# A change to a kernel

A Trainium2 kernel in raw Bass. Each change is traced through the code before it is run; then its result is given, and at the end why.

## The inputs

From the reference program:

~~~python
kernel_name = 'mk_gnn_preln_d1_gnn_r8_ac0864'
_drawn_inputs = setup_inputs
def setup_inputs(seed: int=0):
    np.random.seed(seed)
    _w = jnp.asarray
    def _rec_inputs():
        import jax
        import jax.numpy as jnp
        _gk = jax.random.key(seed)
        x = -0.0005121 + 1.001 * jax.random.normal(jax.random.fold_in(_gk, 1), (12500, 64), jnp.float32)
        src = jax.random.randint(jax.random.fold_in(_gk, 2), (200000,), 0, 12500, jnp.int32)
        dst = jnp.minimum((12500 * jax.random.uniform(jax.random.fold_in(_gk, 3), (200000,)) ** 2.0).astype(jnp.int32), 99999)
        _o = jnp.argsort(dst, stable=True)
        src = src[_o]
        dst = dst[_o]
        return (x, src, dst)
    x, src, dst = _rec_inputs()
    def _L0_gnn_setup():
        import jax, jax.numpy as jnp
        import numpy as np
        N_NODES = 6250
        N_EDGES = 100000
        D_FEAT = 64
        D_HID = 128
        key = jax.random.key(seed)
        k_hid, k_w1, k_w2, k_src, k_dst = jax.random.split(key, 5)
        hid = jax.random.normal(k_hid, (N_NODES, D_FEAT), dtype=jnp.float32)
        W1 = jax.random.normal(k_w1, (2 * D_FEAT, D_HID), dtype=jnp.float32) * (1.0 / np.sqrt(2 * D_FEAT))
        b1 = jnp.zeros((D_HID,), dtype=jnp.float32)
        W2 = jax.random.normal(k_w2, (D_HID, D_FEAT), dtype=jnp.float32) * (1.0 / np.sqrt(D_HID))
        b2 = jnp.zeros((D_FEAT,), dtype=jnp.float32)
        src_idx = jax.random.randint(k_src, (N_EDGES,), 0, N_NODES, dtype=jnp.int64 if jax.config.jax_enable_x64 else jnp.int32)
        dst_idx = jax.random.randint(k_dst, (N_EDGES,), 0, N_NODES, dtype=jnp.int64 if jax.config.jax_enable_x64 else jnp.int32)
        return {'hid': hid, 'W1': W1, 'b1': b1, 'W2': W2, 'b2': b2, 'src_idx': src_idx, 'dst_idx': dst_idx}
    _L0_gnn_all = _L0_gnn_setup()
    _L0_gnn_in = {k: v for k, v in _L0_gnn_all.items() if k in ('W1', 'b1', 'W2', 'b2')}
    del _L0_gnn_all
    return {'x': x, 'src': src, 'dst': dst, 'L0_gnn_W1': _L0_gnn_in['W1'], 'L0_gnn_b1': _L0_gnn_in['b1'], 'L0_gnn_W2': _L0_gnn_in['W2'], 'L0_gnn_b2': _L0_gnn_in['b2']}
def setup_inputs(seed=0):
    import zlib
    import numpy as np
    out = dict(_drawn_inputs(seed))
    spreads = {'L0_gnn_b1': (0.0, 0.1), 'L0_gnn_b2': (0.0, 0.1)}
    factors = {}
    for name, (base, spread) in spreads.items():
        noise = np.random.default_rng([zlib.crc32(name.encode()), seed]).standard_normal(out[name].shape)
        drawn = base * np.exp(spread * noise) if base else spread * noise
        out[name] = jnp.asarray(drawn.astype(out[name].dtype))
    for name, factor in factors.items():
        out[name] = (out[name] * factor).astype(out[name].dtype)
    return out
~~~

## The kernel

This version passes the check below. Parts that the changes do not touch are left out, as marked.

~~~python
from contextlib import ExitStack
import concourse.bass as bass
from concourse import mybir
F32 = mybir.dt.float32
BF16 = mybir.dt.bfloat16
I32 = mybir.dt.int32
ALU = mybir.AluOpType
ACT = mybir.ActivationFunctionType
AX = mybir.AxisListType
NODES, FEAT, HID, EDGES = 12500, 64, 128, 200000
EPS = 1e-5
NP = 125
NT = NODES // NP
GT = 10
GROUPS = NT // GT
SPLIT = 112
XT = 20
LOADS = NT // XT
GC = GT * FEAT
WIN = 128
QE = 512
QUADS = -(-EDGES // QE)
FULL = EDGES // QE
REST = EDGES - FULL * QE
CHUNKS = -(-EDGES // 128)
QT = -(-QUADS // 128)
RING = 12
PAD = 65535
MOST = NODES // WIN + 2
ACOLS = 12800
LEAD = 9
MEMBERS = 4
BT = 4
BATCHES = NT // BT
STORES = (0, 6, 12, 18, 23, BATCHES)
PLACES = RING * 4 * HID // (BT * FEAT)
POOL_BATCHES = 4
EARLY = 4
LAG = 3
CENTRED, HS, STAGES = 4, 3, 3
def gnn_kernel(nc, x, src, dst, W1, b1, W2, b2, out):
    p_table = nc.dram_tensor("p_table", [NODES, HID], F32).ap()
    q_table = nc.dram_tensor("q_table", [NODES + WIN, HID], F32).ap()
    ctx = ExitStack()
    with ctx:
        def sb(name, shape, dt=F32):
            return ctx.enter_context(nc.sbuf_tensor(name, shape, dt))
        def sem(name):
            return ctx.enter_context(nc.semaphore(name))
        def sems(names):
            return [sem(n) for n in names.split()]
        ident = sb("ident", [128, 128])
# ... lines 53 to 55 left out
        w1 = sb("w1", [128, 2, 2, HID])
        b1_all = sb("b1_all", [NP, HID])
        w2 = sb("w2", [HID, 128])
        b2_all = sb("b2_all", [NP, FEAT])
        xs = sb("xs", [NP, NT, FEAT])
        area = sb("area", [128, ACOLS])
        count = area[0:1, :]
        def of_area(rows, at, k, cols, **dims):
            return area[0:rows, at + k * cols:at + (k + 1) * cols].rearrange("p (a b) -> p a b", **dims)
        hs = [of_area(NP, 0, k, GC, a=GT) for k in range(HS)]
        ht = [of_area(128, HS * GC, n, NP * GT // 2, a=GT // 2) for n in range(GROUPS)]
        stage = [of_area(NP, HS * GC + NT * NP // 2, k, GT * HID, a=GT) for k in range(STAGES)]
        mean = sb("mean", [NP, NT])
        total = sb("total", [NP, NT])
        stats = sb("stats", [NP, 2, 3, GT])
        eps = sb("eps", [NP, 1])
        acc = sb("acc", [128, ACOLS])
        NE = QT * QE
# ... lines 74 to 79 left out
        spans_i = sb("spans_i", [1, QT * 128], I32)
# ... lines 81 to 87 left out
        g = sb("g", [128, RING, 4 * HID])
        qw = sb("qw", [WIN, RING, HID])
        rows = g[:, :, :].rearrange("p k c -> p (k c)")
        b2_any = rows[0:NP, :].rearrange("p (b t f) -> p b t f", t=BT, f=FEAT)
        centred = [rows[0:NP, k * GC:(k + 1) * GC].rearrange("p (t f) -> p t f", t=GT) for k in range(CENTRED)]
        windows_of = g[0:1, 1, :].bitcast(I32)
        member = sb("member", [128, MEMBERS, 4, WIN])
# ... lines 95 to 97 left out
        spread = sb("spread", [WIN, 2, 4, 128])
        z = sb("z", [128, 2, 4 * HID])
        r = sb("r", [128, 2, 4 * HID])
        count_t = sb("count_t", [NP, NT])
        most, inverse, any_edge = mean, total, b1_all[:, 0:NT]
        zeros = spread[:, 1, 3, :]
        real = r[:, 0, :]
        bank = [ctx.enter_context(nc.psum_tensor(f"bank{i}", [128, 512], F32)) for i in range(8)]
        z_bank, u_bank, t_bank = bank[0:2], bank[2:4], [bank[4 + k][:, :].bitcast(BF16) for k in (0, 1)]
        c_bank = bank[6:8]
        h_bank, rows_bank = bank[0:2], [bank[2:5], bank[5:8]]
        rows_ready, rows_in, rows_used, w_loaded, m_made, m_copied, m_turned, m_spread, q_spread, z_made, r_made, \
            u_made, u_added, item_done, all_added = sems(
                "rows_ready rows_in rows_used w_loaded m_made m_copied m_turned m_spread q_spread z_made r_made "
                "u_made u_added item_done all_added")
        high_done, real_done, span_done, span_psum, span_done_i, widest_done, windows_shifted, windows_counted = sems(
            "high_done real_done span_done span_psum span_done_i widest_done windows_shifted windows_counted")
        eps_there = sem("eps_there")
        consts, pads, w1_zero, zeroed, w_in, b1_in, w2_in, b2_in, src_in, dst_in, q_pad = sems(
            "consts pads w1_zero zeroed w_in b1_in w2_in b2_in src_in dst_in q_pad")
# ... lines 118 to 124 left out
        all_out = [32 * len(range(k, GROUPS, STAGES)) for k in range(STAGES)]
        q_all_out = [32 * len(range((k - GROUPS) % STAGES, GROUPS, STAGES)) for k in range(STAGES)]
        u_zero, count_zero = sems("u_zero count_zero")
        idx_ready, member_done, member16_done, t_psum, c_psum, spread_done, zq_done, z_done, r_done, u_psum, u_done, \
            c_done = sems("idx_ready member_done member16_done t_psum c_psum spread_done zq_done z_done r_done u_psum "
                          "u_done c_done")
        gathered = [sem(f"gathered{k}") for k in range(RING)]
        window_in = [sem(f"window_in{k}") for k in range(RING)]
        count_in, any_done, most_done, inverse_done, b2_first, b2_scaled, b2_added, o_psum, res_done, out_done = sems(
            "count_in any_done most_done inverse_done b2_first b2_scaled b2_added o_psum res_done out_done")
        block = ctx.enter_context(nc.Block())
        x_v = x.rearrange("(p t) f -> p t f", t=NT)
        out_v = out.rearrange("(p t) f -> p t f", t=NT)
        p_v = p_table.rearrange("(p t) h -> p t h", t=NT)
        q_v = q_table[0:NODES, :].rearrange("(p t) h -> p t h", t=NT)
        def columns_of(table, t):
            return table[:, QE * t:QE * (t + 1)].rearrange("e (q c) -> e c q", c=4)
# ... lines 142 to 145 left out
        def rounds(eng, first, last, step):
            whole = (last - first) // RING
            with eng.Fori(0, whole) as i:
                for j in range(first, first + RING):
                    step(i * RING + j, j % RING, i + j // RING)
            for n in range(first + whole * RING, last):
                step(n, n % RING, n // RING)
        def chunks_of(n):
            return CHUNKS - 4 * n if isinstance(n, int) and n == QUADS - 1 else 4
        def if_one_window(eng, fast, general):
            eng.wait_ge(widest_done, 1)
            most_nodes = eng.value_load(widest[0:1, 0:1], min_val=0, max_val=NODES - 1)
            with eng.If(most_nodes < WIN):
                fast()
            with eng.Else():
                general()
        def window_start(eng, low_n, j):
            return nc.s_assert_within(eng.snap(low_n + j * WIN), 0, NODES - 1, skip_runtime_bounds_check_because=
                                      "the quad's windows start at or below its largest dst")
# ... lines 165 to 167 left out
        def items(eng, per_quad, per_window, after=None):
            count_items = eng.alloc_register("items")
            eng.reg_mov(count_items, 1)
            eng.wait_ge(windows_counted, 1)
            with eng.Fori(0, QUADS) as n:
                if per_quad:
                    per_quad(n)
                quad_windows = eng.value_load(windows_of[0:1, bass.ds(n, 1)], min_val=0, max_val=MOST)
                with eng.Fori(0, quad_windows) as j:
                    per_window(n, j, eng.snap(count_items))
                    eng.reg_add(count_items, count_items, 1)
                if after:
                    after(n)
            return eng.snap(count_items)
        def done(n):
            return n + (1 + RING)
        @block.sync
        def _(sp):
# ... lines 186 to 221 left out
            def fast():
                rounds(sp, 0, QUADS, load_window)
                sp.wait_ge(c_done, done(QUADS - 1))
            def general():
                def load_general(n, j, m):
                    low_n = sp.value_load(base_i[0:1, bass.ds(n, 1)], min_val=0, max_val=NODES - 1)
                    at = window_start(sp, low_n, j)
                    sp.wait_ge(item_done, m)
                    sp.dma_start(qw[:, 0, :], q_table[bass.ds(at, WIN), :]).then_inc(w_loaded, 16)
                items(sp, None, load_general)
                sp.wait_ge(all_added, 1)
            if_one_window(sp, fast, general)
            sp.dma_start(count_t[:, :], count[:, 0:NODES].rearrange("o (p t) -> o p t", t=NT)).then_inc(count_in, 16)
            for b, end in zip(STORES, STORES[1:]):
                s = slice(BT * b, BT * end)
                sp.wait_ge(res_done, BT * end)
                sp.dma_start(out_v[0:SPLIT, s, :], xs[0:SPLIT, s, :]).then_inc(out_done, 16)
                sp.dma_start(out_v[SPLIT:NP, s, :], xs[SPLIT:NP, s, :]).then_inc(out_done, 16)
            sp.wait_ge(out_done, 32 * (len(STORES) - 1))
        @block.gpsimd
        def _(pool):
            nc.gpsimd.memset(src_i[:, QT - 1, :], 0).then_inc(pads, 1)
            nc.gpsimd.memset(dst_i[:, QT - 1, :], PAD).then_inc(pads, 1)
            nc.gpsimd.memset(w1[:, :, :, :], 0.0).then_inc(w1_zero, 1)
            nc.gpsimd.memset(w2[:, :], 0.0).then_inc(w1_zero, 1)
            nc.gpsimd.memset(eps[:, :], EPS).then_inc(eps_there, 1)
            nc.gpsimd.memset(ident[:, :], 0.0).then_inc(consts, 1)
            pool.wait_ge(consts, 1)
            nc.gpsimd.affine_select(out=ident[:, :], in_=ident[:, :], compare_op=ALU.not_equal, fill=1.0,
                                    base=0, pattern=[[-1, 128]], channel_multiplier=1).then_inc(consts, 1)
            pool.wait_ge(consts, 2)
            nc.gpsimd.tensor_copy(ident16[:, :], ident[:, :]).then_inc(consts, 1)
            nc.gpsimd.iota(columns[:, :], pattern=[[1, WIN]], base=0, channel_multiplier=0,
                           allow_small_or_imprecise_dtypes=True).then_inc(consts, 1)
# ... lines 256 to 278 left out
            def gather(n, k, use):
                ready = pool.to_reg(n + 1)
                pool.wait_ge(p_out[0], all_out[0])
                pool.wait_ge(idx_ready, ready)
                for j in range(chunks_of(n)):
                    nc.gpsimd.indirect_dma_start(
                        out=g[:, k, j * HID:(j + 1) * HID], out_offset=None, in_=p_table,
                        in_offset=bass.IndirectOffsetOnAxis(ap=idx[:, k, j:j + 1], axis=0)).then_inc(gathered[k], 16)
            def general():
                first_rows_in(pool)
                def gather_general(n):
# ... lines 290 to 292 left out
                    for j in range(4):
                        nc.gpsimd.indirect_dma_start(
                            out=g[:, 0, j * HID:(j + 1) * HID], out_offset=None, in_=p_table,
                            in_offset=bass.IndirectOffsetOnAxis(ap=idx[:, 0, j:j + 1], axis=0)).then_inc(rows_in, 16)
                with pool.Fori(0, QUADS) as n:
                    gather_general(n)
            for n in range(RING):
                gather(n, n, 0)
            if_one_window(pool, lambda: rounds(pool, RING, QUADS, gather), general)
            pool.wait_ge(b2_in, 16)
            pool.wait_ge(any_done, 1)
            for b in range(BATCHES):
                s = slice(BT * b, BT * (b + 1))
                if b < POOL_BATCHES:
                    nc.gpsimd.tensor_tensor(b2_any[:, b], any_edge[:, s].unsqueeze(2).to_broadcast([NP, BT, FEAT]),
                                            b2_all[:, :].unsqueeze(1).to_broadcast([NP, BT, FEAT]),
                                            ALU.mult).then_inc(b2_first, 1)
                    pool.wait_ge(b2_first, b + 1)
                else:
                    pool.wait_ge(b2_scaled, BT * (b - POOL_BATCHES + 1))
                nc.gpsimd.tensor_tensor(xs[:, s, :], xs[:, s, :], b2_any[:, b % PLACES], ALU.add).then_inc(b2_added, 1)
        @block.scalar
        def _(act):
            nc.scalar.preload_act_table(ACT.Sqrt)
            act.dma_start(b1_all[:, :], b1.rearrange("(o h) -> o h", o=1).to_broadcast([NP, HID])).then_inc(b1_in, 16)
            act.dma_start(b2_all[:, :], b2.rearrange("(o f) -> o f", o=1).to_broadcast([NP, FEAT])).then_inc(b2_in, 16)
            act.wait_ge(w1_zero, 2)
            for half in (0, 1):
                act.dma_start(w1[FEAT * half:FEAT * (half + 1), half, :, :],
                              W1.rearrange("(a f) h -> f a h", a=2)).then_inc(w_in, 16)
            act.dma_start(w2[:, 0:FEAT], W2).then_inc(w2_in, 16)
            def root_of(n):
                act.wait_ge(ss_done, n + 1)
                nc.scalar.activation(stats[:, n % 2, 1, :], stats[:, n % 2, 0, :], ACT.Sqrt, bias=eps[:, :],
                                     scale=1.0 / FEAT).then_inc(std_done, 1)
            def ht_of(n):
                act.wait_ge(ht_psum, n + 1)
# ... lines 330 to 353 left out
            for n in range(RING):
                nc.scalar.copy(idx[:, n, :], src_e[:, n * 4:n * 4 + 4]).then_inc(idx_ready, 1)
            act.wait_ge(base_psum, 1)
            nc.scalar.copy(base[:, :], bank[0][:, :]).then_inc(base_done, 1)
            act.wait_ge(dst_table, QT)
            act.wait_ge(zeroed, 1)
            nc.scalar.copy(acc[:, :], zeros[:, 0:1].to_broadcast([128, ACOLS])).then_inc(u_zero, 1)
            for credit in (member16_done, spread_done, r_done):
                act.sem_inc(credit, RING)
            def indices_of(n, k):
                act.wait_ge(z_done, done(n - RING))
                nc.scalar.copy(idx[:, k, :], src_e[:, bass.ds(n * 4, 4)]).then_inc(idx_ready, 1)
            def spread_of(n, k, use):
                act.wait_ge(t_psum, done(n))
                act.wait_ge(zq_done, done(n - 2))
                w = 128 * chunks_of(n)
                nc.scalar.copy(spread[:, k % 2, :, :].rearrange("p c e -> p (c e)")[:, 0:w],
                               t_bank[k % 2][:, 0:w]).then_inc(spread_done, 1)
            def relu(n, k, use):
                w = HID * chunks_of(n)
                act.wait_ge(z_done, done(n))
                act.wait_ge(u_psum, done(n - 2))
                nc.scalar.activation(r[:, k % 2, 0:w], z[:, k % 2, 0:w], ACT.Relu).then_inc(r_done, 1)
            def member16_of(n, k, use):
                act.wait_ge(member_done, done(n))
                act.wait_ge(u_psum, done(n - MEMBERS))
                c = chunks_of(n)
                nc.scalar.copy(member16[:, k % MEMBERS, 0:c, :], member[:, k % MEMBERS, 0:c, :]).then_inc(member16_done, 1)
            def quads(n, k, use):
                here = isinstance(n, int)
                if not here or RING <= n + LEAD < QUADS:
                    indices_of(n + LEAD, (k + LEAD) % RING)
                if here and n == 2:
                    act.wait_ge(q_pad, 16)
                    act.wait_ge(count_zero, 16)
                if not here or 1 <= n <= QUADS:
                    spread_of(n - 1, (k - 1) % RING, 0)
                if not here or 2 <= n <= QUADS + 1:
                    relu(n - 2, (k - 2) % RING, 0)
                if not here or n < QUADS:
                    member16_of(n, k, 0)
            def fast():
                for n in range(LAG):
                    quads(n, n, 0)
                rounds(act, LAG, QUADS - LEAD, quads)
                for n in range(QUADS - LEAD, QUADS + LAG):
                    quads(n, n % RING, n // RING)
            def general():
# ... lines 402 to 405 left out
                def window_general(n, j, m):
                    act.wait_ge(m_made, m)
                    nc.scalar.copy(member16[:, 0, :, :], member[:, 0, :, :]).then_inc(m_copied, 1)
                    act.wait_ge(m_turned, m)
                    nc.scalar.copy(spread[:, 0, :, :].rearrange("p c e -> p (c e)"), t_bank[0][:, 0:512])\
                        .then_inc(m_spread, 1)
                    act.wait_ge(z_made, m)
                    nc.scalar.activation(r[:, 0, :], z[:, 0, :], ACT.Relu).then_inc(r_made, 1)
                items(act, indices_general, window_general)
            if_one_window(act, fast, general)
            act.wait_ge(b2_in, 16)
            act.wait_ge(any_done, 1)
            for t in range(BT * POOL_BATCHES, NT):
                if t % BT == 0 and t >= BT * PLACES:
                    act.wait_ge(b2_added, t // BT - PLACES + 1)
                nc.scalar.activation(b2_any[:, t // BT % PLACES, t % BT, :], b2_all[:, :], ACT.Copy,
                                     scale=any_edge[:, t:t + 1]).then_inc(b2_scaled, 1)
        @block.vector
        def _(dve):
            def mean_of(n):
                s = slice(n * GT, (n + 1) * GT)
                dve.wait_ge(x_in[n * GT // XT], 32)
                nc.vector.tensor_reduce(total[:, s], xs[:, s, :], AX.X, ALU.add).then_inc(total_done, 1)
                dve.wait_ge(total_done, n + 1)
                nc.vector.tensor_scalar(mean[:, s], total[:, s], 1.0 / FEAT, None, ALU.mult).then_inc(mean_done, 1)
# ... lines 431 to 443 left out
            def rel_of(t):
                dve.wait_ge(dst_psum, t + 1)
                w = base[:, 128 * t:128 * (t + 1)].rearrange("e (o q) -> e o q", o=1)
                nc.vector.tensor_tensor(columns_of(rel_e, t), tile_of(bank[t % 2]), w.to_broadcast([128, 4, 128]),
                                        ALU.subtract).then_inc(dst_table, 1)
# ... lines 449 to 485 left out
            for n in range(GROUPS):
# ... lines 487 to 492 left out
                for m, t, w in parts(GT):
                    nc.vector.tensor_tensor(stage[k][:, t:t + w, :],
                                            rows_bank[n % 2][m][0:NP, 0:HID * w].rearrange("p (t h) -> p t h", t=w),
                                            b1_all[:, :].unsqueeze(1).to_broadcast([NP, w, HID]),
                                            ALU.add).then_inc(q_staged, 1)
                if n < QT:
                    rel_of(n)
            for credit in (member_done, z_done, u_done, c_done):
                dve.sem_inc(credit, RING)
            def members_of(n, k, use):
                dve.wait_ge(u_psum, done(n - MEMBERS))
                dve.wait_ge(member16_done, done(n - MEMBERS))
                for j in range(chunks_of(n)):
                    last = nc.vector.tensor_scalar(member[:, k % MEMBERS, j, :], columns[:, :],
                                                   rel_e[:, bass.ds(n * 4 + j, 1)], None, ALU.is_equal)
                last.then_inc(member_done, 1)
            def add_rows(n, k, use):
                w = HID * chunks_of(n)
                dve.wait_ge(zq_done, done(n))
                dve.wait_ge(gathered[k], use * 64 + 16 * chunks_of(n))
                dve.wait_ge(r_done, done(n - 2))
                nc.vector.tensor_tensor(z[:, k % 2, 0:w], z_bank[k % 2][:, 0:w], g[:, k, 0:w],
                                        ALU.add).then_inc(z_done, 1)
            def window_of(n, of):
                at = dve.value_load(base_i[0:1, bass.ds(n, 1)], min_val=0, max_val=NODES - 1)
                return of[:, bass.ds(at, WIN)]
            def add_counts(n, k, use):
                c = window_of(n, count)
                dve.wait_ge(c_psum, done(n))
                dve.wait_ge(c_done, done(n - 1))
                nc.vector.tensor_tensor(c, c, c_bank[k % 2][0:1, 0:WIN], ALU.add).then_inc(c_done, 1)
            def add_sums(n, k, use):
                u = window_of(n, acc)
                dve.wait_ge(u_psum, done(n))
                dve.wait_ge(u_done, done(n - 1))
                nc.vector.tensor_tensor(u, u, u_bank[k % 2][:, 0:WIN], ALU.add).then_inc(u_done, 1)
            def scales():
                dve.wait_ge(count_in, 16)
                nc.vector.tensor_scalar(any_edge[:, :], count_t[:, :], 1.0, None, ALU.min).then_inc(any_done, 1)
                nc.vector.tensor_scalar(most[:, :], count_t[:, :], 1.0, None, ALU.max).then_inc(most_done, 1)
                dve.wait_ge(most_done, 1)
                nc.vector.reciprocal(inverse[:, :], most[:, :]).then_inc(inverse_done, 1)
            def quads(n, k, use):
                here = isinstance(n, int)
                if not here or n < QUADS:
                    members_of(n, k, 0)
                if here and n == 1:
                    dve.wait_ge(count_zero, 16)
                if not here or 1 <= n <= QUADS:
                    add_counts(n - 1, (k - 1) % RING, 0)
                if not here or 2 <= n <= QUADS + 1:
                    add_rows(n - 2, (k - 2) % RING, use - (1 if k < 2 else 0))
                if here and n == QUADS + 1:
                    scales()
                if here and n == 3:
                    dve.wait_ge(u_zero, 1)
                if not here or n >= 3:
                    add_sums(n - 3, (k - 3) % RING, 0)
            def fast():
                for n in range(LAG):
                    quads(n, n, 0)
                rounds(dve, LAG, QUADS - LEAD, quads)
                for n in range(QUADS - LEAD, QUADS + LAG):
                    quads(n, n % RING, n // RING)
            def general():
# ... lines 558 to 568 left out
                def window_general(n, j, m):
                    low_n = dve.value_load(base_i[0:1, bass.ds(n, 1)], min_val=0, max_val=NODES - 1)
                    at = window_start(dve, low_n, j)
                    u, c = acc[:, bass.ds(at, WIN)], count[:, bass.ds(at, WIN)]
                    gathers = dve.to_reg((n + 1) * 64)
                    dve.wait_ge(item_done, m)
                    for k in range(4):
                        last = nc.vector.tensor_scalar(member[:, 0, k, :], columns[:, :], shift[:, bass.ds(j, 1)],
                                                       rel_e[:, bass.ds(n * 4 + k, 1)], ALU.add, ALU.is_equal)
                    last.then_inc(m_made, 1)
                    dve.wait_ge(q_spread, m)
                    dve.wait_ge(rows_in, gathers)
                    nc.vector.tensor_tensor(z[:, 0, :], z_bank[0][:, :], g[:, 0, :], ALU.add).then_inc(z_made, 1)
                    dve.wait_ge(u_made, m)
                    nc.vector.tensor_tensor(u, u, u_bank[0][:, 0:WIN], ALU.add).then_inc(u_added, 1)
                    dve.wait_ge(u_added, m)
                    nc.vector.tensor_tensor(c, c, c_bank[0][0:1, 0:WIN], ALU.add).then_inc(item_done, 1)
                def quad_done(n):
                    dve.sem_inc(rows_used, 1)
                dve.wait_ge(item_done, items(dve, None, window_general, quad_done))
                dve.sem_inc(all_added, 1)
                scales()
            if_one_window(dve, fast, general)
            dve.wait_ge(inverse_done, 1)
            for b in range(BATCHES):
                dve.wait_ge(o_psum, b + 1)
                dve.wait_ge(b2_added, b + 1)
                for t in range(BT * b, BT * (b + 1)):
                    nc.vector.scalar_tensor_tensor(xs[:, t, :], bank[b % 8][0:NP, 128 * (t % BT):128 * (t % BT) + FEAT],
                                                   inverse[:, t:t + 1], xs[:, t, :],
                                                   ALU.mult, ALU.add).then_inc(res_done, 1)
        @block.tensor
        def _(pe):
            def transposed(table, t, to, psum):
                for c in range(4):
                    last = nc.tensor.transpose(to[:, 128 * c:128 * (c + 1)], table[:, t, 128 * c:128 * (c + 1)],
                                               ident[:, :])
                last.then_inc(psum, 1)
# ... lines 607 to 649 left out
            for n in range(GROUPS):
# ... lines 651 to 655 left out
                if n < QT:
                    if n < 2:
                        pe.wait_ge(*((base_done, 1), (span_done_i, 1))[n])
                    else:
                        pe.wait_ge(dst_table, n - 1)
                    transposed(dst_f, n, bank[n % 2], dst_psum)
            pe.wait_ge(q_staged, 3 * GROUPS)
            for credit in (t_psum, c_psum, zq_done, u_psum):
                pe.sem_inc(credit, RING)
            def spread_q(n, k, use):
                pe.wait_ge(spread_done, done(n))
                pe.wait_ge(window_in[k], use * 16 + 16)
                pe.wait_ge(z_done, done(n - 2))
                for j in range(chunks_of(n)):
                    last = nc.tensor.matmul(z_bank[k % 2][:, HID * j:HID * (j + 1)], spread[:, k % 2, j, :],
                                            qw[:, k, :], start=True, stop=True)
                last.then_inc(zq_done, 1)
            def sum_edges(n, k, use):
                pe.wait_ge(r_done, done(n))
                pe.wait_ge(u_done, done(n - 2))
                sums = u_bank[k % 2]
                chunks = chunks_of(n)
                for c in range(chunks):
                    last = nc.tensor.matmul(sums[:, 0:WIN], r[:, k % 2, HID * c:HID * (c + 1)],
                                            member[:, k % MEMBERS, c, :], start=c == 0, stop=c == chunks - 1)
                last.then_inc(u_psum, 1)
            def transpose_members(n, k, use):
                pe.wait_ge(member16_done, done(n))
                pe.wait_ge(spread_done, done(n - 2))
                for c in range(chunks_of(n)):
                    last = nc.tensor.transpose(t_bank[k % 2][:, 128 * c:128 * (c + 1)], member16[:, k % MEMBERS, c, :],
                                               ident16[:, :])
                last.then_inc(t_psum, 1)
                pe.wait_ge(c_done, done(n - 2))
                for c in range(chunks_of(n)):
                    last = nc.tensor.matmul(c_bank[k % 2][0:1, 0:WIN], ones16[:, :], member16[:, k % MEMBERS, c, :],
                                            start=c == 0, stop=c == chunks_of(n) - 1)
                last.then_inc(c_psum, 1)
            def quads(n, k, use):
                here = isinstance(n, int)
                if not here or 1 <= n <= QUADS:
                    spread_q(n - 1, (k - 1) % RING, use - (0 if k else 1))
                if not here or 2 <= n <= QUADS + 1:
                    sum_edges(n - 2, (k - 2) % RING, 0)
                if not here or n < QUADS:
                    transpose_members(n, k, 0)
            def fast():
                for n in range(LAG):
                    quads(n, n, 0)
                rounds(pe, LAG, QUADS - LEAD, quads)
                for n in range(QUADS - LEAD, QUADS + LAG):
                    quads(n, n % RING, n // RING)
                pe.wait_ge(u_done, done(QUADS - 1))
                pe.wait_ge(c_done, done(QUADS - 1))
            def general():
                def window_general(n, j, m):
                    loads = pe.to_reg(m * 16)
                    pe.wait_ge(m_copied, m)
                    for c in range(4):
                        last = nc.tensor.transpose(t_bank[0][:, 128 * c:128 * (c + 1)], member16[:, 0, c, :],
                                                   ident16[:, :])
                    last.then_inc(m_turned, 1)
                    pe.wait_ge(m_spread, m)
                    pe.wait_ge(w_loaded, loads)
                    for c in range(4):
                        last = nc.tensor.matmul(z_bank[0][:, HID * c:HID * (c + 1)], spread[:, 0, c, :], qw[:, 0, :],
                                                start=True, stop=True)
                    last.then_inc(q_spread, 1)
                    pe.wait_ge(r_made, m)
                    for c in range(4):
                        nc.tensor.matmul(u_bank[0][:, 0:WIN], r[:, 0, HID * c:HID * (c + 1)], member[:, 0, c, :],
                                         start=c == 0, stop=c == 3)
                    for c in range(4):
                        last = nc.tensor.matmul(c_bank[0][0:1, 0:WIN], ones16[:, :], member16[:, 0, c, :],
                                                start=c == 0, stop=c == 3)
                    last.then_inc(u_made, 1)
                items(pe, None, window_general)
                pe.wait_ge(all_added, 1)
            if_one_window(pe, fast, general)
            pe.wait_ge(w2_in, 16)
            for b in range(BATCHES):
                if b >= 8:
                    pe.wait_ge(res_done, BT * (b - 7))
                for t in range(BT):
                    node = slice(BT * b + t, BT * b + t + (NP - 1) * NT + 1, NT)
                    last = nc.tensor.matmul(bank[b % 8][0:NP, 128 * t:128 * (t + 1)], acc[:, node], w2[:, :],
                                            start=True, stop=True)
                last.then_inc(o_psum, 1)
_INS = ["x", "src", "dst", "L0_gnn_W1", "L0_gnn_b1", "L0_gnn_W2", "L0_gnn_b2"]
def kernel(**inputs):
# ... lines 746 to 751 left out
    for name in _INS:
        a = _np.ascontiguousarray(inputs[name])
        arrays[f"in_{name}_dram"] = a
        args.append(nc.dram_tensor(f"in_{name}_dram", a.shape, _mybir.dt.from_np(a.dtype), kind="ExternalInput").ap())
    out = nc.dram_tensor("out_0_dram", [NODES, FEAT], F32, kind="ExternalOutput").ap()
# ... lines 757 to 760 left out
~~~

## The check

Each version is built for the chip and then run in the instruction-level simulator with its race detector on. The run must end, and the outputs must be finite and agree with the reference within bounds. A version can fail by a data race, a semaphore race, a deadlock, NaN or inf, wrong values, a read of memory that it has not written, or a refusal by the build. The simulator fills memory that was never written with NaN and refuses most reads of bytes that still belong to an earlier tile. The race detector takes semaphore waits and drains, with what follows from them, as order. Queue order serves between TensorE's matmuls and transposes, except in the row-tile case below; on another engine it does not order a compute instruction's write after an earlier compute instruction's read, whatever the distance. It also counts as data races, when nothing orders them, two engines on one PSUM bank and 32-partition quadrant, reads included; two matmuls from different row tiles of one tiling mode into one bank and quadrant; and two Pool instructions in which different Q7 cores both read or both write the same 16 partitions, the cores being counted from each operand's start partition. A wait on an engine's compute instruction covers its earlier compute instructions. Most reads of SBUF or PSUM bytes last written under another tensor's name are refused, padding included.

## Change 1, to the kernel above

~~~diff
--- before.py
+++ after.py
@@ -33,10 +33,9 @@
 BT = 4
 BATCHES = NT // BT
 STORES = (0, 6, 12, 18, 23, BATCHES)
-PLACES = RING * 4 * HID // (BT * FEAT)
-POOL_BATCHES = 4
+SHARED = tuple(range(1, 22, 2))
 EARLY = 4
-LAG = 3
+LAG = 4
 CENTRED, HS, STAGES = 4, 3, 3
 def gnn_kernel(nc, x, src, dst, W1, b1, W2, b2, out):
     p_table = nc.dram_tensor("p_table", [NODES, HID], F32).ap()
@@ -56,7 +55,7 @@
         w1 = sb("w1", [128, 2, 2, HID])
         b1_all = sb("b1_all", [NP, HID])
         w2 = sb("w2", [HID, 128])
-        b2_all = sb("b2_all", [NP, FEAT])
+        b2_row = sb("b2_row", [1, 128])
         xs = sb("xs", [NP, NT, FEAT])
         area = sb("area", [128, ACOLS])
         count = area[0:1, :]
@@ -88,7 +87,7 @@
         g = sb("g", [128, RING, 4 * HID])
         qw = sb("qw", [WIN, RING, HID])
         rows = g[:, :, :].rearrange("p k c -> p (k c)")
-        b2_any = rows[0:NP, :].rearrange("p (b t f) -> p b t f", t=BT, f=FEAT)
+        scaled = rows[0:NP, :].rearrange("p (b t f) -> p b t f", t=BT, f=FEAT)
         centred = [rows[0:NP, k * GC:(k + 1) * GC].rearrange("p (t f) -> p t f", t=GT) for k in range(CENTRED)]
         windows_of = g[0:1, 1, :].bitcast(I32)
         member = sb("member", [128, MEMBERS, 4, WIN])
@@ -98,8 +97,10 @@
         spread = sb("spread", [WIN, 2, 4, 128])
         z = sb("z", [128, 2, 4 * HID])
         r = sb("r", [128, 2, 4 * HID])
-        count_t = sb("count_t", [NP, NT])
-        most, inverse, any_edge = mean, total, b1_all[:, 0:NT]
+        most, inverse = mean, total
+        count_t = b1_all[:, 0:NT]
+        sums_u = w1[:, 0, :, :]
+        sums_c = spans_i.bitcast(F32)[:, :].rearrange("o (k w) -> o k w", w=WIN)
         zeros = spread[:, 1, 3, :]
         real = r[:, 0, :]
         bank = [ctx.enter_context(nc.psum_tensor(f"bank{i}", [128, 512], F32)) for i in range(8)]
@@ -107,9 +108,9 @@
         c_bank = bank[6:8]
         h_bank, rows_bank = bank[0:2], [bank[2:5], bank[5:8]]
         rows_ready, rows_in, rows_used, w_loaded, m_made, m_copied, m_turned, m_spread, q_spread, z_made, r_made, \
-            u_made, u_added, item_done, all_added = sems(
+            u_made, u_moved, c_moved, v_made, v_added, item_done, all_added = sems(
                 "rows_ready rows_in rows_used w_loaded m_made m_copied m_turned m_spread q_spread z_made r_made "
-                "u_made u_added item_done all_added")
+                "u_made u_moved c_moved v_made v_added item_done all_added")
         high_done, real_done, span_done, span_psum, span_done_i, widest_done, windows_shifted, windows_counted = sems(
             "high_done real_done span_done span_psum span_done_i widest_done windows_shifted windows_counted")
         eps_there = sem("eps_there")
@@ -125,13 +126,14 @@
         all_out = [32 * len(range(k, GROUPS, STAGES)) for k in range(STAGES)]
         q_all_out = [32 * len(range((k - GROUPS) % STAGES, GROUPS, STAGES)) for k in range(STAGES)]
         u_zero, count_zero = sems("u_zero count_zero")
-        idx_ready, member_done, member16_done, t_psum, c_psum, spread_done, zq_done, z_done, r_done, u_psum, u_done, \
-            c_done = sems("idx_ready member_done member16_done t_psum c_psum spread_done zq_done z_done r_done u_psum "
-                          "u_done c_done")
+        idx_ready, member_done, member16_done, t_psum, c_psum, spread_done, zq_done, z_done, r_done, u_psum, v_psum, \
+            v_done, c_done, c_copied, u_copied = sems(
+                "idx_ready member_done member16_done t_psum c_psum spread_done zq_done z_done r_done u_psum v_psum "
+                "v_done c_done c_copied u_copied")
         gathered = [sem(f"gathered{k}") for k in range(RING)]
         window_in = [sem(f"window_in{k}") for k in range(RING)]
-        count_in, any_done, most_done, inverse_done, b2_first, b2_scaled, b2_added, o_psum, res_done, out_done = sems(
-            "count_in any_done most_done inverse_done b2_first b2_scaled b2_added o_psum res_done out_done")
+        b2_zero, count_in, most_done, inverse_done, o_psum, scaled_done, added_done, res_done, out_done = sems(
+            "b2_zero count_in most_done inverse_done o_psum scaled_done added_done res_done out_done")
         block = ctx.enter_context(nc.Block())
         x_v = x.rearrange("(p t) f -> p t f", t=NT)
         out_v = out.rearrange("(p t) f -> p t f", t=NT)
@@ -179,6 +181,8 @@
                 if after:
                     after(n)
             return eng.snap(count_items)
+        def shared(b):
+            return sum(k < b for k in SHARED)
         def done(n):
             return n + (1 + RING)
         @block.sync
@@ -234,7 +238,8 @@
             sp.dma_start(count_t[:, :], count[:, 0:NODES].rearrange("o (p t) -> o p t", t=NT)).then_inc(count_in, 16)
             for b, end in zip(STORES, STORES[1:]):
                 s = slice(BT * b, BT * end)
-                sp.wait_ge(res_done, BT * end)
+                sp.wait_ge(res_done, BT * (end - shared(end)))
+                sp.wait_ge(added_done, shared(end))
                 sp.dma_start(out_v[0:SPLIT, s, :], xs[0:SPLIT, s, :]).then_inc(out_done, 16)
                 sp.dma_start(out_v[SPLIT:NP, s, :], xs[SPLIT:NP, s, :]).then_inc(out_done, 16)
             sp.wait_ge(out_done, 32 * (len(STORES) - 1))
@@ -244,6 +249,7 @@
             nc.gpsimd.memset(dst_i[:, QT - 1, :], PAD).then_inc(pads, 1)
             nc.gpsimd.memset(w1[:, :, :, :], 0.0).then_inc(w1_zero, 1)
             nc.gpsimd.memset(w2[:, :], 0.0).then_inc(w1_zero, 1)
+            nc.gpsimd.memset(b2_row[:, :], 0.0).then_inc(b2_zero, 1)
             nc.gpsimd.memset(eps[:, :], EPS).then_inc(eps_there, 1)
             nc.gpsimd.memset(ident[:, :], 0.0).then_inc(consts, 1)
             pool.wait_ge(consts, 1)
@@ -299,28 +305,21 @@
             for n in range(RING):
                 gather(n, n, 0)
             if_one_window(pool, lambda: rounds(pool, RING, QUADS, gather), general)
-            pool.wait_ge(b2_in, 16)
-            pool.wait_ge(any_done, 1)
-            for b in range(BATCHES):
+            for m, b in enumerate(SHARED):
                 s = slice(BT * b, BT * (b + 1))
-                if b < POOL_BATCHES:
-                    nc.gpsimd.tensor_tensor(b2_any[:, b], any_edge[:, s].unsqueeze(2).to_broadcast([NP, BT, FEAT]),
-                                            b2_all[:, :].unsqueeze(1).to_broadcast([NP, BT, FEAT]),
-                                            ALU.mult).then_inc(b2_first, 1)
-                    pool.wait_ge(b2_first, b + 1)
-                else:
-                    pool.wait_ge(b2_scaled, BT * (b - POOL_BATCHES + 1))
-                nc.gpsimd.tensor_tensor(xs[:, s, :], xs[:, s, :], b2_any[:, b % PLACES], ALU.add).then_inc(b2_added, 1)
+                pool.wait_ge(scaled_done, BT * (m + 1))
+                nc.gpsimd.tensor_tensor(xs[:, s, :], xs[:, s, :], scaled[:, m], ALU.add).then_inc(added_done, 1)
         @block.scalar
         def _(act):
             nc.scalar.preload_act_table(ACT.Sqrt)
             act.dma_start(b1_all[:, :], b1.rearrange("(o h) -> o h", o=1).to_broadcast([NP, HID])).then_inc(b1_in, 16)
-            act.dma_start(b2_all[:, :], b2.rearrange("(o f) -> o f", o=1).to_broadcast([NP, FEAT])).then_inc(b2_in, 16)
             act.wait_ge(w1_zero, 2)
             for half in (0, 1):
                 act.dma_start(w1[FEAT * half:FEAT * (half + 1), half, :, :],
                               W1.rearrange("(a f) h -> f a h", a=2)).then_inc(w_in, 16)
             act.dma_start(w2[:, 0:FEAT], W2).then_inc(w2_in, 16)
+            act.wait_ge(b2_zero, 1)
+            act.dma_start(b2_row[:, 0:FEAT], b2.rearrange("(o f) -> o f", o=1)).then_inc(b2_in, 16)
             def root_of(n):
                 act.wait_ge(ss_done, n + 1)
                 nc.scalar.activation(stats[:, n % 2, 1, :], stats[:, n % 2, 0, :], ACT.Sqrt, bias=eps[:, :],
@@ -358,7 +357,7 @@
             act.wait_ge(dst_table, QT)
             act.wait_ge(zeroed, 1)
             nc.scalar.copy(acc[:, :], zeros[:, 0:1].to_broadcast([128, ACOLS])).then_inc(u_zero, 1)
-            for credit in (member16_done, spread_done, r_done):
+            for credit in (member16_done, spread_done, r_done, c_copied, u_copied):
                 act.sem_inc(credit, RING)
             def indices_of(n, k):
                 act.wait_ge(z_done, done(n - RING))
@@ -369,6 +368,14 @@
                 w = 128 * chunks_of(n)
                 nc.scalar.copy(spread[:, k % 2, :, :].rearrange("p c e -> p (c e)")[:, 0:w],
                                t_bank[k % 2][:, 0:w]).then_inc(spread_done, 1)
+            def copy_counts(n, k, use):
+                act.wait_ge(c_psum, done(n))
+                act.wait_ge(v_psum, done(n - 4))
+                nc.scalar.copy(sums_c[:, k % 4, :], c_bank[k % 2][0:1, 0:WIN]).then_inc(c_copied, 1)
+            def copy_sums(n, k, use):
+                act.wait_ge(u_psum, done(n))
+                act.wait_ge(v_psum, done(n - 2))
+                nc.scalar.copy(sums_u[:, k % 2, :], u_bank[k % 2][:, 0:WIN]).then_inc(u_copied, 1)
             def relu(n, k, use):
                 w = HID * chunks_of(n)
                 act.wait_ge(z_done, done(n))
@@ -388,6 +395,13 @@
                     act.wait_ge(count_zero, 16)
                 if not here or 1 <= n <= QUADS:
                     spread_of(n - 1, (k - 1) % RING, 0)
+                if here and n == 1:
+                    act.wait_ge(span_done_i, 1)
+                    act.wait_ge(widest_done, 1)
+                if not here or 1 <= n <= QUADS:
+                    copy_counts(n - 1, (k - 1) % RING, 0)
+                if not here or 3 <= n <= QUADS + 2:
+                    copy_sums(n - 3, (k - 3) % RING, 0)
                 if not here or 2 <= n <= QUADS + 1:
                     relu(n - 2, (k - 2) % RING, 0)
                 if not here or n < QUADS:
@@ -411,15 +425,17 @@
                         .then_inc(m_spread, 1)
                     act.wait_ge(z_made, m)
                     nc.scalar.activation(r[:, 0, :], z[:, 0, :], ACT.Relu).then_inc(r_made, 1)
+                    act.wait_ge(u_made, m)
+                    nc.scalar.copy(sums_u[:, 0, :], u_bank[0][:, 0:WIN]).then_inc(u_moved, 1)
+                    nc.scalar.copy(sums_c[:, 0, :], c_bank[0][0:1, 0:WIN]).then_inc(c_moved, 1)
                 items(act, indices_general, window_general)
             if_one_window(act, fast, general)
-            act.wait_ge(b2_in, 16)
-            act.wait_ge(any_done, 1)
-            for t in range(BT * POOL_BATCHES, NT):
-                if t % BT == 0 and t >= BT * PLACES:
-                    act.wait_ge(b2_added, t // BT - PLACES + 1)
-                nc.scalar.activation(b2_any[:, t // BT % PLACES, t % BT, :], b2_all[:, :], ACT.Copy,
-                                     scale=any_edge[:, t:t + 1]).then_inc(b2_scaled, 1)
+            act.wait_ge(inverse_done, 1)
+            for m, b in enumerate(SHARED):
+                act.wait_ge(o_psum, b + 1)
+                for t in range(BT):
+                    nc.scalar.activation(scaled[:, m, t, :], bank[b % 8][0:NP, 128 * t:128 * t + FEAT], ACT.Copy,
+                                         scale=inverse[:, BT * b + t:BT * b + t + 1]).then_inc(scaled_done, 1)
         @block.vector
         def _(dve):
             def mean_of(n):
@@ -497,7 +513,7 @@
                                             ALU.add).then_inc(q_staged, 1)
                 if n < QT:
                     rel_of(n)
-            for credit in (member_done, z_done, u_done, c_done):
+            for credit in (member_done, z_done, v_done, c_done):
                 dve.sem_inc(credit, RING)
             def members_of(n, k, use):
                 dve.wait_ge(u_psum, done(n - MEMBERS))
@@ -521,14 +537,13 @@
                 dve.wait_ge(c_psum, done(n))
                 dve.wait_ge(c_done, done(n - 1))
                 nc.vector.tensor_tensor(c, c, c_bank[k % 2][0:1, 0:WIN], ALU.add).then_inc(c_done, 1)
-            def add_sums(n, k, use):
-                u = window_of(n, acc)
-                dve.wait_ge(u_psum, done(n))
-                dve.wait_ge(u_done, done(n - 1))
-                nc.vector.tensor_tensor(u, u, u_bank[k % 2][:, 0:WIN], ALU.add).then_inc(u_done, 1)
+            def add_products(n, k, use):
+                v = window_of(n, acc)
+                dve.wait_ge(v_psum, done(n))
+                dve.wait_ge(v_done, done(n - 1))
+                nc.vector.tensor_tensor(v, v, u_bank[k % 2][:, 2 * WIN:3 * WIN], ALU.add).then_inc(v_done, 1)
             def scales():
                 dve.wait_ge(count_in, 16)
-                nc.vector.tensor_scalar(any_edge[:, :], count_t[:, :], 1.0, None, ALU.min).then_inc(any_done, 1)
                 nc.vector.tensor_scalar(most[:, :], count_t[:, :], 1.0, None, ALU.max).then_inc(most_done, 1)
                 dve.wait_ge(most_done, 1)
                 nc.vector.reciprocal(inverse[:, :], most[:, :]).then_inc(inverse_done, 1)
@@ -544,10 +559,10 @@
                     add_rows(n - 2, (k - 2) % RING, use - (1 if k < 2 else 0))
                 if here and n == QUADS + 1:
                     scales()
-                if here and n == 3:
+                if here and n == 4:
                     dve.wait_ge(u_zero, 1)
-                if not here or n >= 3:
-                    add_sums(n - 3, (k - 3) % RING, 0)
+                if not here or n >= 4:
+                    add_products(n - 4, (k - 4) % RING, 0)
             def fast():
                 for n in range(LAG):
                     quads(n, n, 0)
@@ -569,7 +584,7 @@
                 def window_general(n, j, m):
                     low_n = dve.value_load(base_i[0:1, bass.ds(n, 1)], min_val=0, max_val=NODES - 1)
                     at = window_start(dve, low_n, j)
-                    u, c = acc[:, bass.ds(at, WIN)], count[:, bass.ds(at, WIN)]
+                    v, c = acc[:, bass.ds(at, WIN)], count[:, bass.ds(at, WIN)]
                     gathers = dve.to_reg((n + 1) * 64)
                     dve.wait_ge(item_done, m)
                     for k in range(4):
@@ -579,9 +594,9 @@
                     dve.wait_ge(q_spread, m)
                     dve.wait_ge(rows_in, gathers)
                     nc.vector.tensor_tensor(z[:, 0, :], z_bank[0][:, :], g[:, 0, :], ALU.add).then_inc(z_made, 1)
-                    dve.wait_ge(u_made, m)
-                    nc.vector.tensor_tensor(u, u, u_bank[0][:, 0:WIN], ALU.add).then_inc(u_added, 1)
-                    dve.wait_ge(u_added, m)
+                    dve.wait_ge(v_made, m)
+                    nc.vector.tensor_tensor(v, v, u_bank[0][:, 2 * WIN:3 * WIN], ALU.add).then_inc(v_added, 1)
+                    dve.wait_ge(v_added, m)
                     nc.vector.tensor_tensor(c, c, c_bank[0][0:1, 0:WIN], ALU.add).then_inc(item_done, 1)
                 def quad_done(n):
                     dve.sem_inc(rows_used, 1)
@@ -591,8 +606,9 @@
             if_one_window(dve, fast, general)
             dve.wait_ge(inverse_done, 1)
             for b in range(BATCHES):
+                if b in SHARED:
+                    continue
                 dve.wait_ge(o_psum, b + 1)
-                dve.wait_ge(b2_added, b + 1)
                 for t in range(BT * b, BT * (b + 1)):
                     nc.vector.scalar_tensor_tensor(xs[:, t, :], bank[b % 8][0:NP, 128 * (t % BT):128 * (t % BT) + FEAT],
                                                    inverse[:, t:t + 1], xs[:, t, :],
@@ -659,8 +675,10 @@
                     else:
                         pe.wait_ge(dst_table, n - 1)
                     transposed(dst_f, n, bank[n % 2], dst_psum)
+            pe.wait_ge(w2_in, 16)
+            pe.wait_ge(b2_in, 16)
             pe.wait_ge(q_staged, 3 * GROUPS)
-            for credit in (t_psum, c_psum, zq_done, u_psum):
+            for credit in (t_psum, c_psum, zq_done, u_psum, v_psum):
                 pe.sem_inc(credit, RING)
             def spread_q(n, k, use):
                 pe.wait_ge(spread_done, done(n))
@@ -672,7 +690,7 @@
                 last.then_inc(zq_done, 1)
             def sum_edges(n, k, use):
                 pe.wait_ge(r_done, done(n))
-                pe.wait_ge(u_done, done(n - 2))
+                pe.wait_ge(v_done, done(n - 2))
                 sums = u_bank[k % 2]
                 chunks = chunks_of(n)
                 for c in range(chunks):
@@ -687,10 +705,18 @@
                                                ident16[:, :])
                 last.then_inc(t_psum, 1)
                 pe.wait_ge(c_done, done(n - 2))
+                pe.wait_ge(c_copied, done(n - 2))
                 for c in range(chunks_of(n)):
                     last = nc.tensor.matmul(c_bank[k % 2][0:1, 0:WIN], ones16[:, :], member16[:, k % MEMBERS, c, :],
                                             start=c == 0, stop=c == chunks_of(n) - 1)
                 last.then_inc(c_psum, 1)
+            def products_of(k, of_sums, of_counts):
+                nc.tensor.matmul(u_bank[k][:, 2 * WIN:3 * WIN], w2[:, :], of_sums, start=True, stop=False)
+                return nc.tensor.matmul(u_bank[k][:, 2 * WIN:3 * WIN], b2_row[:, :], of_counts, start=False, stop=True)
+            def products_w2(n, k, use):
+                pe.wait_ge(u_copied, done(n))
+                pe.wait_ge(c_copied, done(n))
+                products_of(k % 2, sums_u[:, k % 2, :], sums_c[:, k % 4, :]).then_inc(v_psum, 1)
             def quads(n, k, use):
                 here = isinstance(n, int)
                 if not here or 1 <= n <= QUADS:
@@ -699,13 +725,15 @@
                     sum_edges(n - 2, (k - 2) % RING, 0)
                 if not here or n < QUADS:
                     transpose_members(n, k, 0)
+                if not here or 3 <= n <= QUADS + 2:
+                    products_w2(n - 3, (k - 3) % RING, 0)
             def fast():
                 for n in range(LAG):
                     quads(n, n, 0)
                 rounds(pe, LAG, QUADS - LEAD, quads)
                 for n in range(QUADS - LEAD, QUADS + LAG):
                     quads(n, n % RING, n // RING)
-                pe.wait_ge(u_done, done(QUADS - 1))
+                pe.wait_ge(v_done, done(QUADS - 1))
                 pe.wait_ge(c_done, done(QUADS - 1))
             def general():
                 def window_general(n, j, m):
@@ -729,17 +757,21 @@
                         last = nc.tensor.matmul(c_bank[0][0:1, 0:WIN], ones16[:, :], member16[:, 0, c, :],
                                                 start=c == 0, stop=c == 3)
                     last.then_inc(u_made, 1)
+                    pe.wait_ge(u_moved, m)
+                    pe.wait_ge(c_moved, m)
+                    products_of(0, sums_u[:, 0, :], sums_c[:, 0, :]).then_inc(v_made, 1)
                 items(pe, None, window_general)
                 pe.wait_ge(all_added, 1)
             if_one_window(pe, fast, general)
-            pe.wait_ge(w2_in, 16)
             for b in range(BATCHES):
                 if b >= 8:
-                    pe.wait_ge(res_done, BT * (b - 7))
+                    if b - 8 in SHARED:
+                        pe.wait_ge(scaled_done, BT * shared(b - 7))
+                    else:
+                        pe.wait_ge(res_done, BT * (b - 7 - shared(b - 7)))
                 for t in range(BT):
                     node = slice(BT * b + t, BT * b + t + (NP - 1) * NT + 1, NT)
-                    last = nc.tensor.matmul(bank[b % 8][0:NP, 128 * t:128 * (t + 1)], acc[:, node], w2[:, :],
-                                            start=True, stop=True)
+                    last = nc.tensor.transpose(bank[b % 8][0:NP, 128 * t:128 * (t + 1)], acc[:, node], ident[:, :])
                 last.then_inc(o_psum, 1)
 _INS = ["x", "src", "dst", "L0_gnn_W1", "L0_gnn_b1", "L0_gnn_W2", "L0_gnn_b2"]
 def kernel(**inputs):
~~~

### Trace

1. Hunks in order.
- Constants: `PLACES`, `POOL_BATCHES` removed; `SHARED` = 1,3,…,21 (11 batches); `LAG` 3→4.
- `b2_all` becomes `b2_row` [1,128]; `b2_any` is renamed `scaled` (view of `g`).
- `count_t` becomes a view of `b1_all`; `sums_u` is a view of `w1[:,0]`; `sums_c` is a view of `spans_i` (QT=4, [1,4,128]).
- New semaphores: `u_moved c_moved v_made v_added v_psum v_done c_copied u_copied b2_zero scaled_done added_done`; helper `shared(b)`.
- SP stores wait on `res_done` and `added_done`.
- Pool: memset of `b2_row`; tail adds `scaled` to `xs`.
- ACT: `b2_row` load; credits; `copy_counts` (reads `c_bank`), `copy_sums` (reads `u_bank`); general-path copies; tail scaling from `bank[b%8]`.
- DVE: `add_sums` becomes `add_products` (columns 256:384 of `u_bank`, lag 4); `any_edge` removed; tail skips `SHARED`.
- PE: wait on `w2_in` moved up, wait on `b2_in` added; `products_w2`; `sum_edges` waits `v_done`; tail becomes transposes.

2. Numbers. QUADS = ceil(200000/512) = 391, `done(n)` = n+13, credits 12. So `done(n)` is met after the producer's n-th quad, and `done(-1)` is met by the credit. Banks: `z_bank` 0,1; `u_bank` 2,3; `t_bank` 4,5; `c_bank` 6,7.

3. Which path runs? dst = 12500·u², so the density is lowest near node 12499: 200000/(2·12500) = 8 edges per node. A quad of 512 edges spans about 64 nodes there, under `WIN` = 128. The fast path runs, provided `widest` is that span; its lines are left out.

4. `c_bank` now has two readers. PE writes it in `transpose_members(n)` and increments `c_psum`. DVE `add_counts(n)` is unchanged:
`dve.wait_ge(c_psum, done(n))`, `dve.wait_ge(c_done, done(n - 1))`, then reads `c_bank[k % 2][0:1, 0:WIN]`.
ACT `copy_counts(n)`:
`act.wait_ge(c_psum, done(n))`, `act.wait_ge(v_psum, done(n - 4))`, then reads `c_bank[k % 2][0:1, 0:WIN]`.
Both touch partition 0 of the same bank, quadrant 0. The Trainium skill, "PSUM — Partial Sum Buffer", states that two different engines on one bank and quadrant collide, a ScalarE read against a VectorE read included. The check counts this as a data race. Is either read ordered after the other?

5. Quad 0, bank 6, ACT side. ACT order: `quads(0)`: `member16_of(0)` waits `member_done` 13, i.e. DVE `members_of(0)`. `quads(1)`: `spread_of(0)` waits `t_psum` 13 and `zq_done` 11. Then `span_done_i`, `widest_done`, both prologue events. Then `copy_counts(0)` waits `c_psum` 13 and `v_psum` 9 (credit). The c matmuls of quad 0 waited on `c_done` 11 and `c_copied` 11, both credits. The latest DVE instruction known to ACT is `members_of(0)`, which comes before `add_counts(0)`. ACT's read is not after DVE's.

6. Quad 0, DVE side. DVE order: `members_of(0)`, `members_of(1)` (waits `u_psum` and `member16_done` at 10, credits), `count_zero`, then `add_counts(0)` with `c_psum` 13 and `c_done` 12. `c_psum` 13 carries ACT's `member16_of(0)` only, which is before `copy_counts(0)`. DVE never waits on `c_copied`. Both reads are released by the same increment of `c_psum` to 13, and no chain of waits orders them: a PSUM bank conflict on bank 6, quadrant 0.

7. Middle trip, quad 200 (bank 6). DVE `add_counts(200)` runs in `quads(201)` after `members_of(201)`, which knows `u_psum` and `member16_done` for quad 197. `c_psum` for 200 knows `member16_of(200)`, the end of ACT `quads(200)`; `copy_counts(200)` is in ACT `quads(201)`. In the other direction, ACT knows `member_done` for 200 (DVE `quads(200)`), `v_psum` for 196 and `zq_done` for 198. Through `c_psum` it knows PE's earlier waits on DVE: `z_done` for 197, `v_done` for 196 and `c_done` for 198. None reaches `add_counts(200)`. The last quad, 390, has the same shape, so the conflict is present on every quad.

8. Can the build stop it earlier? `matmul(out[128,128], b2_row[1,128], sums_c[1,128])` has K=1, with both operands starting at partition 0, and M=128. `ones16` with M=1 is a different case, so this is judged on its own: shapes agree as lhsT.T @ rhs, both fp32. The final `transpose` of `acc[:, node]` [128,125] gives [125,128] in fp32, with `ident` [128,128]. ACT reads PSUM and writes SBUF; in its tail Pool touches only `xs` and `scaled`, both SBUF. `scaled` has 6144/256 = 24 places and uses 11. SBUF shrinks. Whether left-out lines use a removed name is not visible. The printed operands are legal.

9. Can a hang come before step 6? ACT `copy_counts(0)` needs PE `quads(0)`, which needs `w2_in`, `b2_in`, `q_staged` 30 and `member16_done` 13. `b2_in` follows `b2_zero` from Pool's early memset, so all arrive. Later: PE `quads(n)` runs `sum_edges(n-2)` and waits `v_done` for n-4. DVE gives that in its `quads(n)`, after `add_rows(n-2)` (needs PE `quads(n-1)`) and `add_counts(n-1)` (PE `quads(n-1)`), with `v_psum` for n-4 also from PE `quads(n-1)`. `products_w2(n-3)` needs ACT `copy_sums(n-3)` in ACT `quads(n)`, after `spread_of(n-1)` and `v_psum` for n-5. The chain points backwards at each link and does not cycle.

10. `u_bank`. For quad m: PE sums, `u_psum`, ACT copy, `u_copied`, PE products, `v_psum`, DVE add, `v_done`, PE `sum_edges(m+2)`. Each hand-over has its wait. The `start=True` of the products clears the bank's bits only after the sums were copied, and the next sums group starts with `start=c == 0`. The K=1 matmul and the K=128 matmul both start at row 0, one row position. This bank is sound.

11. Aliases. `sums_u` overwrites `w1` after `u_psum`, a PE increment later than the prologue's matmuls on `w1`. `sums_c` overwrites `spans_i` after `span_done_i` and `widest_done`; the readers of `spans_i` are left out. All views keep their tensor's name. Slot reuse is closed by `v_psum` at n-4 and n-2. `count_t` overwrites `b1_all` after `c_done`, later on DVE than the staging reads. `b2_row` columns 64:128 are zeroed before the load.

12. Tail. With `LAG` = 4 the loop ends at n = 394; DVE's last `add_products(390)` gives `v_done` 403 = `done(390)`. For b=9, `b-8` = 1 is shared: `scaled_done` ≥ 4·shared(2) = 4, correct. For b=8: `res_done` ≥ 4·(1−0) = 4, correct. Last store: shared(25) = 11, `res_done` 56 = 14·4, `added_done` 11. Each bank has one reader per batch. Values: (W2ᵀu + count·b2)/max(count,1) matches the earlier formula.

13. Weighing. One fault stands: the unordered ScalarE and VectorE reads of `c_bank`, first on bank 6 at quad 0, certain on every schedule because order is judged from waits. No earlier refusal or hang follows from the printed lines. The forecast is a data race, reported as a PSUM bank conflict.

Verdict before the run: it fails with a data race (chance of passing: 4 in 100).

### Result

The version failed with a data race.

~~~text
PsumBankConflict: PSUM bank conflict (core 0): DVE READ(bank6) and the earlier Activation READ(bank6) both use PSUM bank 6, partitions 0-31, and nothing orders them: the earlier instruction is Activation instruction #86 and engine DVE is only synchronized with Activation instructions through #84.
Prior Instruction I-1410 : ACT TensorCopy wait:S[v_psum]>=9 out=[dt.float32@spans_i_set:[[512, 1], [1, 128]]] in=[dt.float32@bank6_set:[[512, 1], [1, 128]]]  update:S[c_copied]++1
Current Instruction I-2373 : DVE TensorTensor out=[dt.float32@area_set:R[DVE_tmp_2376][[12800, 1], [1, 128]]] in=[dt.float32@area_set:R[DVE_tmp_2376][[12800, 1], [1, 128]], dt.float32@bank6_set:[[512, 1], [1, 128]]] op=AluOpType.add  update:S[c_done]++1
~~~

## Trying a fix

Steps 4 to 7 found it: Activation #86 is `copy_counts(0)` (I-1410, `v_psum` 9), DVE's I-2373 is `add_counts(0)`, and DVE knows Activation only through #84. A repair can order the two `bank6` reads; `c_copied` already marks the copy, so `add_counts` can wait on it.

~~~diff
--- before.py
+++ after.py
@@ -536,4 +536,5 @@
                 c = window_of(n, count)
                 dve.wait_ge(c_psum, done(n))
+                dve.wait_ge(c_copied, done(n))
                 dve.wait_ge(c_done, done(n - 1))
                 nc.vector.tensor_tensor(c, c, c_bank[k % 2][0:1, 0:WIN], ALU.add).then_inc(c_done, 1)
~~~

With the credit of 12, `c_copied` reaches `done(n)` exactly when `copy_counts(n)` ends, so DVE reads later on every quad; the next copy on that bank follows `c_done` through `c_psum`. The new wait needs ACT's `quads(n + 1)` only up to its copy, which rests on DVE and PE work of `quads(n)` or earlier, so no cycle appears. What remains is a hidden fault: left-out readers of `spans_i`, or the K=1 matmul. A pass is likely. Chance of passing: 87 in 100.

The patched version passed the check.

The run confirms that the wait on `c_copied` orders the two reads on the fast path, and that no fault was hidden there, `spans_i` and the K=1 matmul included. It exercises no general path; there `c_moved` and `v_made` already order the reads. The patch cures the fault, though the patched version was not run on a chip. It gives up the overlap of the two reads: DVE's add now also waits for what ACT does before its copy, such as `spread_of(n)`. It leaves `add_counts`'s `c_psum` wait redundant.

## Why change 1 failed

The rule is in the message and in the Trainium skill, "PSUM — Partial Sum Buffer": two engines may not use one bank and quadrant unordered, reads included. In the kernel before the change, DVE alone read the counts from `c_bank`, and PE's wait on `c_done` kept its next write behind that read.

On a chip, by that page, overlapping reads raise `PSUM_COLLISION` and mostly return wrong data. Whether these two overlap in time is not run.

The trace in hindsight. The forecast was right, and steps 4 to 6 decided it. Step 7 omits ACT's waits on `z_done` for quad 198, in `relu` and in `indices_of`, which still fall short of `add_counts(200)`. Step 3 rested on the left-out lines for `widest`; the `v_psum` wait of the reported copy shows that the fast path ran. Step 8's doubt over removed names is settled, since the build succeeded. Step 11 rested on left-out readers of `spans_i` and `w1`; the patched version keeps both views and passes, which settles them for the simulator's run only.

To carry over. When a change adds a ScalarE or VectorE read of a PSUM bank, list every other engine that reads or writes that bank and quadrant, and look for a chain of waits or drains that orders the accesses. A shared wait on the producing matmul orders neither reader after the other.
